# A change to a kernel

A Trainium2 kernel in raw Bass. Each change is traced through the code before it is run; then its result is given, and at the end why.

## The inputs

From the reference program:

~~~python
kernel_name = 'mk_gnn_resnorm_d1_gnn_r8_4d5555'
~~~

The reference program's inputs, by name, type and shape:

~~~text
x: float32 [12500, 128]
src: int32 [200000]
dst: int32 [200000]
edge_type_9: int32 [200000]
L0_gnn_W_msg: float32 [128, 128]
L0_gnn_b_msg: float32 [128]
L0_gnn_edge_embed: float32 [9, 128]
L0_gnn_W_ih: float32 [384, 128]
L0_gnn_W_hh: float32 [384, 128]
L0_gnn_b_ih: float32 [384]
L0_gnn_b_hh: float32 [384]
~~~

## The kernel

This version passes the check below. Parts that the changes do not touch are left out, as marked.

~~~python
import math
import concourse.bass as bass
from concourse import mybir
from contextlib import ExitStack
N, H, E, NT = 12500, 128, 200000, 9
P = 128
G = 4
TILES = 1564
ND = 3328
BN = 256
FB = 128
RUN = 16
NQ = ND // FB
CB0 = ND // BN
MOST = 4
HI = 98
HT = NT + 1
HC = HT + HI
TAIL = N - (HI - 1) * P
SPREAD = math.sqrt(E * math.sqrt(ND / N) * (1 - math.sqrt(ND / N)))
T0 = int((E * math.sqrt(ND / N) - 4.5 * SPREAD) // (G * P)) * G
TC = int((E * math.sqrt(ND / N) + 4.5 * SPREAD) // P) + 2
NG = TILES - T0
GROUPS = NG // G
EP = TILES * P
W = 96
NB = 3
RING = 17
OB = 4
KB = 3 * OB
ROUNDS = TILES // RING
GP = 256
R = 4 * BN
NBLK = (N + BN - 1) // BN
ACC = N + 100
DUMP = N
ND2 = 2 * NT
TW = (G - 1) * ND2 + P
BIAS = (32, 64)
EPS = 1e-5
MARGIN = 100.0
PARTS = 49
XU = 4
UNITS = -(-HI // XU)
PRE = UNITS + 2
LEAD = 4
REST = 8
AHEAD = 3
SWITCH = 22
FIRST = 4
STEPS = (3, 4)
READY = 10
SHIFT = 5
TURN_AT = (15, 18)
SUM_AT = 21
XS = 3 * HI * H // 2
BW = HC * FB // 2
F32 = mybir.dt.float32
BF16 = mybir.dt.bfloat16
F16 = mybir.dt.float16
F32R = mybir.dt.float32r
I32 = mybir.dt.int32
U16 = mybir.dt.uint16
ALU = mybir.AluOpType
ACT = mybir.ActivationFunctionType
AX = mybir.AxisListType.X
ET = mybir.EngineType
def place(rank):
    return N * (rank / E) ** 2
def width(g):
    r = min(E, T0 * P + 512 * (g + 1))
    nodes = 512 * 2.0 * N * r / (E * E)
    return min(W, 4 * math.ceil((nodes + 7.0 * math.sqrt(512.0) * nodes / 512 + 4) / 4))
def tiles_for(n, m):
    mean = E * (math.sqrt((n + m) / N) - math.sqrt(n / N))
    return math.ceil((mean + 5.5 * math.sqrt(mean) + 1) / P)
def windows_of(run):
    out, n = [], run * RUN
    while n < (run + 1) * RUN:
        m = max([1] + [k for k in range(2, MOST + 1) if n % RUN + k <= RUN and tiles_for(n, k) == 1])
        out.append((n, m, tiles_for(n, m)))
        n += m
    return out
def even_blocks():
    work = {r: sum(t for _, _, t in windows_of(r)) for r in range(ND // RUN)}
    blocks = [[] for _ in range(NQ)]
    for r in sorted(work, key=lambda r: -work[r]):
        room = [b for b in blocks if len(b) < FB // RUN]
        min(room, key=lambda b: sum(work[k] for k in b)).append(r)
    blocks.sort(key=lambda b: sum(work[k] for k in b))
    return [r for b in blocks[:1] + blocks[:0:-1] for r in b]
RUNS = even_blocks()
NODES = [r * RUN + k for r in RUNS for k in range(RUN)]
PLACE = {n: i for i, n in enumerate(NODES)}
DS = [(n, m, k, tiles) for r in RUNS for n, m, tiles in windows_of(r) for k in range(tiles)]
SLOTS_N = len(DS)
J = -(-SLOTS_N // P)
PIECES = [(0, 4), (4, 8), (8, J)]
TURNS = [(a, min(a + 4, J)) for a in range(0, J, 4)]
BANKS = ND // MOST
def pieces(e):
    n, m, _, _ = DS[e]
    out, d = [], 0
    while d < m:
        b, held = divmod(PLACE[n] + d, MOST)
        w = min(m - d, MOST - held)
        out.append((b, held, d, w))
        d += w
    return out
BANK_LAST = {b: e for e in range(SLOTS_N) for b, _, _, _ in pieces(e)}
def slot_table():
    thr = [float(n) for n, _, _, _ in DS] + [0.0] * (J * P - SLOTS_N)
    off = [float(P * k) for _, _, k, _ in DS] + [0.0] * (J * P - SLOTS_N)
    end = [float(n + m) if k == t - 1 else -1.0 for n, m, k, t in DS] + [-1.0] * (J * P - SLOTS_N)
    keys = [n * HC for n in thr]
    return [[t[j * P + p] for t in (thr, off, end, keys) for j in range(J)] for p in range(P)]
STAGES = ("cn", "hh", "su", "rz", "t2", "th", "yt", "bn", "sd", "ln")
SLOTS = (("cn",), ("hh",), ("su", "rz"), ("t2", "th", "zero"), ("yt",), (), ("bn",), ("sd",), ("ln",))
def dense_units():
    units = []
    for q in range(NQ + 1):
        own = [("B", i) for i, d in enumerate(DS) if PLACE[d[0]] // FB == q]
        parts = [("F", q - 1, f) for f in range(PARTS)] if q else []
        dve = sum(0.33 + 0.026 * DS[u[1]][1] for u in own)
        pe = sum(0.03 + 0.045 * DS[u[1]][1] for u in own) + 0.35 * len(parts)
        mixed = sorted([((k + 0.5) / len(own), u) for k, u in enumerate(own)] +
                       [((k + 0.5) / PARTS, u) for k, u in enumerate(parts)])
        span = max(dve / 0.67, pe / 0.70)
        units += [(span / len(mixed), u) for _, u in mixed]
        if q:
            units.append((0.0, ("C", q - 1)))
    return units
def schedule():
    units = dense_units()
    total = sum(w for w, _ in units)
    items, lb, ub, low, clear = [], [], [], ND, ND + R
    first, main = list(range(CB0)), list(range(CB0, NBLK))
    done, spent, active, late, added, ahead = 0, 0.0, [], None, 0, None
    def pick(g, top):
        if first and added >= 2 * (first[0] + 1):
            return first.pop(0)
        if main and (g >= GROUPS or top - MARGIN >= BN * (main[0] + 1)):
            return main.pop(0)
        return None
    def step(g, top):
        nonlocal done, low, clear
        out = []
        for a in list(active):
            slot = a.pop(0)
            for it in slot:
                if it[0] == "zero":
                    clear = max(clear, BN * (it[2] + 1) + R)
            out += slot
            if not a:
                active.remove(a)
        if late is None:
            free = not active
        else:
            free = len(active) < 2 and (not active or len(SLOTS) - len(active[-1]) >= SHIFT - 1)
        b = pick(g, top) if free else None
        if b is not None:
            slots = [[(s, done, b) for s in slot if (s != "zero" or b >= CB0) and (s != "cn" or done != ahead)]
                     for slot in SLOTS]
            if b >= CB0:
# ... lines 165 to 198 left out
        late = done
# ... lines 200 to 202 left out
ITEMS, LB, UB, LATE = schedule()
WG = [width(g) for g in range(GROUPS)]
ORDER = [it[2] for it in ITEMS if it[0] == "hh"]
POS = {b: i for i, b in enumerate(ORDER)}
STORES = [BN // RUN if b < CB0 else 2 if b == NBLK - 1 else 1 for b in ORDER]
def stored(i):
    return 16 * sum(STORES[i % 2:i + 1:2])
def updates_before():
    n, start, out = 0, 0, {}
    for it in ITEMS:
        if it[0] in ("G", "end"):
            start = n
        if it[0] in ("cn", "su"):
            out[(it[0], it[1])] = start
        out[it] = n
        if it[0] == "wrap":
            start = n + 2
        n += {"GA": 1, "zero": 1, "wrap": 2}.get(it[0], 0)
    return out
BEFORE = updates_before()
def table_of(i, slow):
    return 0 if not slow and ORDER[i] < CB0 else 1
def counted(i, slow):
    return sum(table_of(j, slow) for j in range(i + 1))
def last_count(i, slow):
    return max([j + 1 for j in range(i) if table_of(j, slow)], default=0)
def gnn_kernel(nc, x, xT, xN, srcT, dstT, typT, dstG, dstC, dstS, dstB, rec, srcA, typA, dstE, low, table, masks,
               wmsg, bmsg, embT, wihT, whhT, bih, bhh, out):
    ctx = ExitStack()
    with ctx:
        def sb(name, shape, dt=F32):
            return ctx.enter_context(nc.sbuf_tensor(name, shape, dt))
        def pb(name, shape):
            return ctx.enter_context(nc.psum_tensor(name, shape, F32))
        def sem(name):
            return ctx.enter_context(nc.semaphore(name))
        mem = sb("mem", [P, XS + 2 * (R + W) + 2 * BW])
        xs = mem[:, 0:XS].bitcast(BF16).rearrange("p (h c f) -> p h c f", c=3, h=HI)
        ring = mem[:, XS:XS + 2 * (R + W)].rearrange("p (a n) -> p a n", a=2)
        bw = [mem[:, XS + 2 * (R + W) + k * BW:XS + 2 * (R + W) + (k + 1) * BW] for k in range(2)]
        Bb = [b.bitcast(F16).rearrange("p (h d) -> p h d", h=HC) for b in bw]
# ... lines 244 to 249 left out
        def early(n):
            at[0] += n
            assert at[0] <= BW
            return bw[0][:, at[0] - n:at[0]]
# ... lines 254 to 268 left out
        fineI = words[:, 0:J * P].bitcast(I32).rearrange("p (j e) -> p j e", j=J)
        one = sb("one", [P, 1])
        gbI = sb("gbI", [1, GROUPS], I32)
        vi = sb("vi", [1, 8])
        flag = sb("flag", [1, 1], I32)
        iota = sb("iota", [P, MOST * HC], F16)
        ident = sb("ident", [P, P])
        nid = sb("nid", [P, P], BF16)
        pid = sb("pid", [P, P], BF16)
        xg = sb("xg", [P, RING, 3 * H], BF16)
        ohs = sb("ohs", [P, AHEAD, G * W])
        lbF = ohs[0:1, :, :].rearrange("p a w -> p (a w)")[:, 0:3 * GROUPS]
        tohb = sb("tohb", [P, AHEAD, TW], BF16)
        ohk = sb("ohk", [P, KB, MOST * HC], BF16)
        junk = ohk[:, :, :].rearrange("p k n -> p (k n)")
        chk = junk[0:1, 0:6 * GROUPS].bitcast(F32)
        ohl = sb("ohl", [P, KB, P], BF16)
        head = ohl[:, :, :].rearrange("p k n -> p (k n)").bitcast(F32)
        tab = head[:, 0:4 * J]
        thr, off, end, keys = (tab[:, k * J:(k + 1) * J] for k in range(4))
        cnt1, cnt2, blkI, recP = (head[:, k * J:(k + 1) * J] for k in range(4, 8))
        blkI, recP = blkI.bitcast(I32), recP.bitcast(I32)
        badc = head[:, 8 * J:9 * J + 2]
        sel = sb("sel", [P, NT - 1 + P], BF16)
        tohs = sb("tohs", [P, ND2])
        spare = sb("spare", [P, 1])
        mm = sb("mm", [P, 2, 2])
        wms = sb("wms", [P, H])
        embs = sb("embs", [P, ND2])
        bmc = sb("bmc", [P, 1])
        mask = sb("mask", [P, 2])
        wih = sb("wih", [P, 3 * H])
        wihc = sb("wihc", [P, 3 * H])
        whh = sb("whh", [P, 3 * H])
        emw = sb("emw", [P, 4 * H], F32R)
        cnts = sb("cnts", [P, 2, BN], F32R)
        eps = sb("eps", [P, 1])
        xb = sb("xb", [P, 2, BN])
        arena = sb("arena", [P, 8 * BN])
        x1 = arena[:, :].rearrange("p (c n) -> p c n", c=4)
        rz = arena[:, 0:2 * BN].rearrange("p (s n) -> p s n", s=2)
        tn = arena[:, 2 * BN:4 * BN].rearrange("p (a s h) -> p a s h", a=2, s=2)
        y = arena[:, 4 * BN:5 * BN].rearrange("p (s h) -> p s h", s=2)
        spill = sb("spill", [P, BN])
        rows = arena[:, 0:4 * BN].rearrange("p (a g) -> p a g", a=2)
        yos = [t.rearrange("p (s h) -> p s h", s=2) for t in (arena[:, 5 * BN:6 * BN], spill[:, :])]
        den = arena[:, 6 * BN:7 * BN]
        xn = arena[:, 7 * BN:8 * BN].rearrange("p (s h) -> p s h", s=2)
        st = sb("st", [P, 2, 6])
        mv = sb("mv", [P, 2, 2])
        rs = sb("rs", [P, 2])
        sd = sb("sd", [P, 2])
        x_d = nc.dram_tensor("x_split", (N, 3 * H), BF16, kind="Internal").ap()
        g_d = nc.dram_tensor("g_scratch", (2 * GP,), F32, kind="Internal").ap()
        psb = pb("psb", [P, NB, 512])
        psf = pb("psf", [P, 2, 512])
        psg = pb("psg", [P, 512])
        pAB = pb("pAB", [P, 2, 512])
        xbank = [pAB[:, 0, :], pAB[:, 1, :], psf[:, 0, :], psf[:, 1, :]]
        g2 = psg[:, 0:2 * W].rearrange("p (a w) -> p a w", a=2)
        g2s = psg[:, 0:2 * P].rearrange("p (a w) -> p a w", a=2)
        names = ("s_idx s_gl s_dt s_tl s_lb s_w s_io s_id s_d s_mg s_sg s_bg s_fl s_tab s_dc s_so "
                 "s_blk s_ptr s_z s_bad s_sum s_prm s_tm s_te s_cp s_si s_st "
                 "s_bi s_em s_cn s_used s_oh s_grp s_acc s_ok s_kd s_eb s_fd s_toh s_tr s_sl s_main "
                 "s_e18 s_wp s_wc s_xn s_hh s_pm s_rz s_t2 s_n s_y s_mv s_sd s_ln s_xc s_p1 s_xe s_p2 s_xl s_xw s_nid").split()
        S = {n: sem(n) for n in names}
        s_g = [sem(f"s_g{i}") for i in range(RING)]
        s_o = [sem(f"s_o{i}") for i in range(2)]
        s_x = [sem(f"s_x{i}") for i in range(2)]
        s_xd = [sem(f"s_xd{i}") for i in range(4)]
        s_fine = [sem(f"s_fine{i}") for i in range(len(PIECES))]
        s_rec = [sem(f"s_rec{i}") for i in range(len(PIECES))]
        def xg32(slot):
            return xg[:, slot, 0:2 * H].bitcast(F32)
        def onehots(g):
            w = WG[g]
            f = ohs[:, g % AHEAD, 0:G * w]
            halves = f.bitcast(BF16).rearrange("p (g w k) -> p g w k", g=G, k=2)
            return f.rearrange("p (g w) -> p g w", g=G), halves[:, :, :, 1]
        def unit(u):
            return u * XU, min((u + 1) * XU, HI)
        def ring_at(b):
            o = (b * BN - ND) % R
            return slice(o, o + BN)
        def read_flag(engine):
            return nc.values_load(flag[0:1, 0:1], engines=[engine], min_val=0, max_val=100,
                                  skip_runtime_bounds_check_because="a count of violated conditions")
        def store(sp, i):
            b = ORDER[i]
            n0 = b * BN
            yo = yos[i % 2]
            sp.wait_ge(S["s_ln"], i + 1)
            if b < CB0:
                for k in range(BN // RUN):
# ... lines 363 to 371 left out
        def _(sp):
            sp.dma_start(coarseI, dstC.partition_broadcast(P)).then_inc(S["s_dc"], 16)
            def load_x(u):
                if u >= 4:
                    sp.wait_ge(S["s_p1"], u - 3)
                h0, h1 = unit(u)
                full = min(h1, HI - 1)
                sp.dma_start(x1[:, u % 4, 0:(full - h0) * H].rearrange("p (h f) -> p h f", f=H),
                             x[h0 * P:full * P, :].rearrange("(h p) f -> p h f", p=P)).then_inc(s_xd[u % 4], 16)
                if full < h1:
                    sp.dma_start(x1[0:TAIL, u % 4, (full - h0) * H:(h1 - h0) * H],
                                 x[full * P:N, :]).then_inc(s_xd[u % 4], 16)
# ... lines 384 to 396 left out
            def split_out(u):
                h0, h1 = unit(u)
                full = min(h1, HI - 1)
                sp.wait_ge(S["s_xl"], u + 1)
                sp.dma_start(x_d[h0 * P:full * P, :].rearrange("(h p) f -> p h f", p=P),
                             xs[:, h0:full, :, :].rearrange("p h c f -> p h (c f)")).then_inc(S["s_xw"], 16)
                if full < h1:
                    sp.dma_start(x_d[full * P:N, :],
                                 xs[0:TAIL, full, :, :].rearrange("p c f -> p (c f)")).then_inc(S["s_xw"], 16)
            def finish():
                sp.wait_ge(S["s_xl"], UNITS)
                for i, b in enumerate(ORDER):
                    if i > 1:
                        sp.wait_ge(S["s_hh"], i - 1)
                    sp.dma_start(xb[:, i % 2, :], xT[:, b * BN:(b + 1) * BN]).then_inc(s_x[i % 2], 16)
                    if i:
                        sp.wait_ge(S["s_y"], i)
                    sp.dma_start(xn[:, :, :], xN[b]).then_inc(S["s_xn"], 16)
                    if i > 1:
                        store(sp, i - 2)
# ... lines 417 to 427 left out
        def _(pool):
            pool.iota(iota[:, :], [[1, MOST * HC]], base=0, channel_multiplier=0,
                      allow_small_or_imprecise_dtypes=True).then_inc(S["s_io"], 1)
            pool.memset(ident[:, :], 0.0).then_inc(S["s_id"], 1)
            pool.wait_ge(S["s_id"], 1)
            pool.affine_select(out=ident[:, :], in_=ident[:, :], compare_op=ALU.not_equal, fill=1.0,
                               base=0, pattern=[[-1, P]], channel_multiplier=1).then_inc(S["s_id"], 1)
            pool.memset(ring[:, :, :], 0.0).then_inc(S["s_z"], 1)
            pool.memset(tohb[:, :, :], 0.0).then_inc(S["s_z"], 1)
            pool.memset(cnts[:, :, :].bitcast(F32), 0.0).then_inc(S["s_z"], 1)
            pool.memset(sel[:, :], 0.0).then_inc(S["s_z"], 1)
            pool.wait_ge(S["s_z"], 4)
            ones = [sel[:, NT - 1:NT], sel[:, ND2 - 1:ND2]] + [cnts[p:p + 1, :, :].bitcast(F32) for p in BIAS]
# ... lines 441 to 443 left out
            pool.wait_ge(S["s_idx"], 16)
            def gather(p, split, idx=idx):
                if p >= RING:
                    pool.wait_ge(S["s_used"], p - RING + 1)
                pool.indirect_dma_start(
                    out=xg[:, p % RING, :] if split else xg32(p % RING), out_offset=None, in_=x_d if split else x,
                    in_offset=bass.IndirectOffsetOnAxis(ap=idx[:, p:p + 1], axis=0),
                ).then_inc(s_g[p % RING], 16)
# ... lines 452 to 469 left out
            with pool.If(bad == 0):
                pool.wait_ge(S["s_xw"], 16 * (UNITS + 1))
                for p in range(SWITCH * G, NG):
                    gather(p, True)
# ... lines 474 to 478 left out
        def _(v):
            cnt = [0]
            def link(ins):
                cnt[0] += 1
                ins.then_inc(S["s_d"], 1)
                v.wait_ge(S["s_d"], cnt[0])
            def more(ins):
                cnt[0] += 1
                ins.then_inc(S["s_d"], 1)
            def settle():
                v.wait_ge(S["s_d"], cnt[0])
            v.wait_ge(S["s_id"], 2)
            v.tensor_scalar(pid[:, :], ident[:, :], 1.0, None, ALU.mult)
            v.tensor_scalar(nid[:, :], ident[:, :], -1.0, None, ALU.mult).then_inc(S["s_nid"], 1)
            more(v.memset(one[:, :], 1.0))
            more(v.memset(eps[:, :], EPS))
# ... lines 495 to 505 left out
            def pointers(k):
                j0, j1 = PIECES[k]
                v.wait_ge(s_fine[k], 16 * (j1 - j0))
                for j in range(j0, j1):
                    more(v.tensor_scalar(junk[:, 0:P], fineI[:, j, :], thr[:, j:j + 1], None, ALU.is_lt, ALU.add,
                                         accum_out=cnt2[:, j:j + 1]))
                    settle()
                c1, c2 = cnt1[:, j0:j1], cnt2[:, j0:j1]
                link(v.scalar_tensor_tensor(out=c2, in0=c1, scalar=float(P), in1=c2, op0=ALU.mult, op1=ALU.add))
                link(v.tensor_tensor(c2, c2, off[:, j0:j1], ALU.add))
                v.tensor_scalar(recP[:, j0:j1], c2, 3.0, None, ALU.mult).then_inc(S["s_ptr"], 1)
            def dense_keys(k):
# ... lines 518 to 530 left out
                more(v.tensor_tensor(key0, base, high, ALU.add))
                v.tensor_tensor(kind0, kind0, base, ALU.add).then_inc(S["s_prm"], 1)
            pointers(0)
            v.wait_ge(S["s_gl"], 16)
            v.tensor_reduce(mm[:, 0, :], gI, AX, ALU.min)
            v.tensor_reduce(mm[:, 1, :], gI, AX, ALU.max).then_inc(S["s_mg"], 1)
            pointers(1)
            v.wait_ge(S["s_tl"], 16)
# ... lines 539 to 557 left out
            g0 = gm[0:1, 0, 0:GROUPS]
            def part(t, k, n):
                return t[:, k * GROUPS:k * GROUPS + n]
            more(v.tensor_tensor(part(chk, 0, GROUPS), gm[0:1, 1, 0:GROUPS], g0, ALU.subtract))
# ... lines 562 to 575 left out
            v.wait_ge(S["s_em"], 16 * 2)
            v.tensor_scalar(embs[:, :], embs[:, :], bmc[:, 0:1], None, ALU.add).then_inc(S["s_e18"], 1)
            v.wait_ge(s_rec[2], 16 * (PIECES[2][1] - PIECES[2][0]))
            v.tensor_tensor(badc[:, 0:J], recI[:, :, P - 1, 1], end, ALU.is_lt).then_inc(S["s_bad"], 1)
# ... lines 580 to 588 left out
            def weights():
                v.wait_ge(S["s_wp"], 1)
                v.wait_ge(S["s_bi"], 16 * 2)
                v.wait_ge(S["s_w"], 16 * 4)
                line, rest = rows[:, 0, :], rows[:, 1, :]
                more(v.tensor_scalar(wihc[:, 0:2 * H], pAB[:, 0, 0:2 * H], 1.0, None, ALU.mult))
                more(v.tensor_scalar(wihc[:, 2 * H:3 * H], pAB[:, 0, 2 * H:3 * H], -1.0, None, ALU.mult))
                more(v.tensor_scalar(whh[:, H:2 * H], whh[:, H:2 * H], -1.0, None, ALU.mult))
                link(v.tensor_tensor(line, line, rest, ALU.add))
                more(v.tensor_scalar(line[0:ND2, 0:3 * H], pAB[0:ND2, 1, 0:3 * H], 1.0, None, ALU.mult))
                link(v.memset(line[0:ND2, 3 * H:4 * H], 0.0))
                link(v.tensor_scalar(line[:, 2 * H:3 * H], line[:, 2 * H:3 * H], -1.0, None, ALU.mult))
                link(v.tensor_scalar(emw[:, :], line, 1.0, None, ALU.mult))
                link(v.tensor_tensor(rest, line, emw[:, :].bitcast(F32), ALU.subtract))
                link(v.tensor_scalar(rest, rest, mask[:, 1:2], None, ALU.mult))
                v.scalar_tensor_tensor(out=emw[:, :], in0=emw[:, :].bitcast(F32), scalar=mask[:, 0:1], in1=rest,
                                       op0=ALU.mult, op1=ALU.add).then_inc(S["s_wc"], 1)
            def final(kind, i, b, slow, seen):
                n0 = b * BN
                if kind == "cn":
                    if not table_of(i, slow):
                        return
                    if last_count(i, slow):
                        v.wait_ge(S["s_pm"], last_count(i, slow))
                    if not slow:
                        v.wait_ge(S["s_acc"], seen)
                        v.tensor_copy(cnts[0:ND2, 1, :], ring[0:ND2, 1, ring_at(b)]).then_inc(S["s_cn"], 1)
                    elif b >= CB0:
                        v.tensor_copy(cnts[0:ND2, 1, :], whole[0:ND2, 1, n0:n0 + BN]).then_inc(S["s_cn"], 1)
                    else:
                        for k in range(0, BN, RUN):
                            m = NODES[n0 + k]
                            v.tensor_copy(cnts[0:ND2, 1, k:k + RUN], whole[0:ND2, 1, m:m + RUN])
                            v.tensor_copy(den[:, k:k + RUN], whole[:, 0, m:m + RUN])
                        v.drain().then_inc(S["s_cn"], 1)
                elif kind == "t2":
                    v.wait_ge(S["s_rz"], i + 1)
                    v.wait_ge(S["s_pm"], i + 1)
                    link(v.tensor_tensor(tn[:, 0, :, :], pAB[:, :, 3 * H:4 * H], rz[:, :, 0:H], ALU.mult))
                    v.tensor_tensor(tn[:, 1, :, :], tn[:, 0, :, :], pAB[:, :, 0:H], ALU.add).then_inc(S["s_t2"], 1)
                elif kind == "yt":
                    v.wait_ge(S["s_n"], i + 1)
                    v.wait_ge(S["s_xn"], 16 * (i + 1))
                    link(v.tensor_tensor(tn[:, 0, :, :], xn[:, :, :], tn[:, 1, :, :], ALU.subtract))
                    link(v.tensor_tensor(tn[:, 0, :, :], tn[:, 0, :, :], rz[:, :, H:2 * H], ALU.mult))
                    v.scalar_tensor_tensor(out=y[:, :, :], in0=xn[:, :, :], scalar=2.0, in1=tn[:, 0, :, :],
                                           op0=ALU.mult, op1=ALU.subtract).then_inc(S["s_y"], 1)
                elif kind == "bn":
                    v.wait_ge(S["s_y"], i + 1)
                    for s in range(2):
                        more(v.bn_stats(st[:, s, :], y[:, s, :]))
                    for s in range(2):
                        v.wait_ge(S["s_d"], cnt[0] - 1 + s)
                        ins = v.bn_aggr(mv[:, s, :], st[:, s, :])
                    ins.then_inc(S["s_mv"], 1)
                elif kind == "ln":
                    v.wait_ge(S["s_sd"], i + 1)
                    yo = yos[i % 2]
                    if i > 1:
                        v.wait_ge(s_o[i % 2], stored(i - 2))
                    link(v.reciprocal(rs[:, :], sd[:, :]))
                    for s in range(2):
                        ins = v.tensor_scalar(yo[:, s, :], y[:, s, :], mv[:, s, 0:1], rs[:, s:s + 1],
                                              ALU.subtract, ALU.mult)
                    ins.then_inc(S["s_ln"], 1)
                    v.wait_ge(S["s_ln"], i + 1)
                elif kind == "zero":
                    v.wait_ge(S["s_pm"], i + 1)
                    v.wait_ge(S["s_acc"], seen)
                    v.memset(ring[:, :, ring_at(b)], 0.0).then_inc(S["s_acc"], 1)
            linked = cnt[0]
            with v.If(bad == 0):
                settle()
                regs = {}
                def prepare(it):
# ... lines 664 to 674 left out
                    elif it[0] == "B":
# ... lines 676 to 679 left out
                        if a >= KB:
                            v.wait_ge(S["s_kd"], a - KB + len(group))
                        k, m = len(group), max(DS[e][1] for e in group)
                        nodes = ohk[:, a % KB:a % KB + k, 0:m * HC].rearrange("p k (d c) -> p k d c", c=HC)
                        numbers = iota[:, 0:m * HC].rearrange("p (d c) -> p d c", c=HC)
                        def pairs(value, c0, c1):
                            w = (c1 - c0) // 2
                            return v.tensor_tensor(
                                nodes[:, :, :, c0:c1],
                                numbers[:, :, HT:HT + c1 - c0].unsqueeze(1).to_broadcast([P, k, m, c1 - c0]),
                                value[:, a:a + k, :].unsqueeze(2).to_broadcast([P, k, m * w, 2]),
                                ALU.is_equal)
                        pairs(key, HT, HC)
                        pairs(sort, 0, HT)
                        v.tensor_tensor(
                            ohl[:, a % KB:a % KB + k, :].rearrange("p k (c t) -> p k c t", t=2),
                            iota[:, 0:P].rearrange("p (c t) -> p c t", t=2).unsqueeze(1).to_broadcast([P, k, P // 2, 2]),
                            lo[:, a:a + k, :].unsqueeze(2).to_broadcast([P, k, P // 2, 2]),
                            ALU.is_equal).then_inc(S["s_ok"], 1)
                def load_bases(table, at, k, hi):
                    _, vals = nc.values_load_multi_w_load_instructions(
                        table[0:1, at:at + k], engines=[ET.DVE], min_val=0, max_val=hi,
                        skip_runtime_bounds_check_because="the least destination of a group is a node")
                    return vals
                def consume(it):
                    seen = BEFORE[it]
                    if it[0] == "GA":
                        g = it[1]
                        if g % 4 == 0:
                            for j, q in enumerate(load_bases(gbI, g, min(4, GROUPS - g), R - 1)):
                                regs[g + j] = q
                        v.wait_ge(S["s_grp"], g + 1)
                        if seen:
                            v.wait_ge(S["s_acc"], seen)
                        d = ring[:, :, bass.ds(regs[g], WG[g])]
                        v.tensor_tensor(d, d, g2[:, :, 0:WG[g]], ALU.add).then_inc(S["s_acc"], 1)
                    elif it[0] == "wrap":
                        v.wait_ge(S["s_acc"], seen)
                        m = ring[:, :, 0:W]
                        v.tensor_tensor(m, m, ring[:, :, R:R + W], ALU.add).then_inc(S["s_acc"], 1)
                        v.wait_ge(S["s_acc"], seen + 1)
                        v.memset(ring[:, :, R:R + W], 0.0).then_inc(S["s_acc"], 1)
                    elif it[0] == "weights":
                        weights()
                    elif it[0] in STAGES or it[0] == "zero":
                        final(*it, False, BEFORE[(it[0], it[1])] if it[0] == "cn" else seen)
                ahead = {None: [("G", 0)]}
                for kind, back in (("G", AHEAD - 1), ("B", KB // OB - 1)):
                    own = [it for it in ITEMS if it[0] == kind and (kind == "G" or it[1] % OB == 0)]
                    for a, it in enumerate(own):
                        if it != ("G", 0):
                            ahead.setdefault((own[a - back] if kind == "B" else ("GA", own[a - back][1])) if a >= back
                                             else ("G", 0), []).append(it)
                for it in ahead[None]:
                    prepare(it)
                for it in ITEMS:
                    consume(it)
                    for nxt in ahead.get(it, []):
                        prepare(nxt)
            with v.Else():
                cnt[0] = linked
                settle()
                for done in ("s_p1", "s_p2", "s_xe", "s_xl"):
                    v.wait_ge(S[done], UNITS)
                v.wait_ge(S["s_prm"], len(PIECES))
                v.wait_ge(S["s_te"], 3 * len(TURNS))
                link(v.memset(mem[:, 0:2 * ACC], 0.0))
                v.wait_ge(S["s_st"], 16)
                link(v.tensor_scalar(slow_typ, slow_tI, 0.0, float(NT - 1), ALU.max, ALU.min))
                v.drain().then_inc(S["s_sl"], 1)
                with v.Fori(0, ROUNDS) as i:
# ... lines 751 to 773 left out
        def _(pe):
            def split(t):
                if t < UNITS:
                    h0, h1 = unit(t)
                    m = (h1 - h0) * H
                    pe.wait_ge(s_xd[t % 4], 16 * (t // 4 + 1) + (16 if h1 == HI else 0))
                    if t >= 4:
                        pe.wait_ge(S["s_xl"], t - 3)
                    pe.matmul(xbank[t % 4][:, 0:m], ident[:, :], x1[:, t % 4, 0:m], start=True, stop=True,
                              skip_group_check=True)
                    pe.wait_ge(S["s_xc"], t + 1)
                    pe.matmul(xbank[t % 4][:, 0:m], nid[:, :], xs[:, h0:h1, 0, :], start=False,
                              stop=True, skip_group_check=True).then_inc(S["s_p1"], 1)
                if 1 <= t <= UNITS:
                    h0, h1 = unit(t - 1)
                    m = (h1 - h0) * H
                    pe.wait_ge(S["s_xe"], t)
                    pe.matmul(xbank[(t - 1) % 4][:, 0:m], nid[:, :], xs[:, h0:h1, 1, :], start=False,
                              stop=True, skip_group_check=True).then_inc(S["s_p2"], 1)
            pe.wait_ge(S["s_id"], 2)
            pe.wait_ge(S["s_nid"], 1)
            def turn(a):
                j0, j1 = TURNS[a]
                pe.wait_ge(S["s_prm"], min(a, len(PIECES) - 1) + 1)
                for c in range(3):
                    i = 3 * a + c
                    if i >= NB:
                        pe.wait_ge(S["s_te"], i - NB + 1)
                    for j in range(j0, j1):
                        ins = pe.matmul(psb[:, i % NB, (j - j0) * P:(j - j0 + 1) * P], pre[:, c, j, :], pid[:, :],
                                        start=True, stop=True, skip_group_check=True)
                    ins.then_inc(S["s_tm"], 1)
            for t in range(PRE):
                split(t)
                if t in TURN_AT:
                    turn(TURN_AT.index(t))
                if t == SUM_AT:
                    pe.wait_ge(S["s_bad"], 1)
                    pe.matmul(psg[0:1, 2 * P:2 * P + J + 2], one[:, :], badc, start=True, stop=True,
                              skip_group_check=True).then_inc(S["s_sum"], 1)
            for a in range(len(TURN_AT), len(TURNS)):
                turn(a)
            pe.wait_ge(S["s_fl"], 1)
            bad = read_flag(ET.PE)
            def weights():
                pe.wait_ge(S["s_w"], 16 * 4)
                pe.wait_ge(S["s_e18"], 1)
                pe.wait_ge(S["s_xl"], UNITS)
                pe.matmul(pAB[:, 0, 0:3 * H], wms[:, :], wih[:, :], start=True, stop=True, skip_group_check=True)
                pe.matmul(pAB[0:ND2, 1, 0:3 * H], embs[:, :], wih[:, :], start=True, stop=True,
                          skip_group_check=True).then_inc(S["s_wp"], 1)
            def final(kind, i, b, slow, seen):
                if kind == "hh":
                    if i:
                        pe.wait_ge(S["s_t2"], i)
                    else:
                        pe.wait_ge(S["s_wc"], 1)
                    pe.wait_ge(s_x[i % 2], 16 * (i // 2 + 1))
                    for s in range(2):
                        ins = pe.matmul(pAB[:, s, H:4 * H], xb[:, i % 2, s * P:(s + 1) * P], whh[:, :], start=True, stop=False,
                                        skip_group_check=True)
                    ins.then_inc(S["s_hh"], 1)
                elif kind == "su":
                    if slow:
                        pe.wait_ge(S["s_main"], 1)
                    elif b < CB0:
                        pe.wait_ge(S["s_cp"], 2 * b + 2)
                    else:
                        pe.wait_ge(S["s_acc"], seen)
                    if counted(i, slow):
                        pe.wait_ge(S["s_cn"], counted(i, slow))
                    sums = den if b < CB0 else whole[:, 0, b * BN:(b + 1) * BN] if slow else ring[:, 0, ring_at(b)]
                    for s in range(2):
                        pe.matmul(pAB[:, s, 0:3 * H], sums[:, s * P:(s + 1) * P], wihc[:, :], start=False, stop=False,
                                  skip_group_check=True)
                    for s in range(2):
                        ins = pe.matmul(pAB[:, s, :], cnts[:, table_of(i, slow), s * P:(s + 1) * P], emw[:, :],
                                        start=False, stop=True, skip_group_check=True)
                    ins.then_inc(S["s_pm"], 1)
            with pe.If(bad == 0):
                pe.wait_ge(S["s_id"], 2)
                for it in ITEMS:
                    if it[0] == "G":
# ... lines 857 to 862 left out
                        for j in range(G):
# ... lines 864 to 868 left out
                            else:
                                for c in range(3):
                                    ins = pe.matmul(g2[:, 0, 0:w], xg[:, p % RING, c * H:(c + 1) * H], oh16[:, j, :],
                                                    start=(j == 0 and c == 0), stop=(j == G - 1 and c == 2),
                                                    skip_group_check=True)
                            ins.then_inc(S["s_used"], 1)
                        for j in range(G):
                            ins = pe.matmul(g2[:, 1, 0:w], tohb[:, g % AHEAD, j * ND2:j * ND2 + P], oh16[:, j, :], start=False,
                                            stop=(j == G - 1), skip_group_check=True)
                        ins.then_inc(S["s_grp"], 1)
                    elif it[0] == "B":
                        e = it[1]
                        _, _, k, tiles = DS[e]
                        if e == 0:
                            pe.wait_ge(S["s_te"], 3 * len(TURNS))
                        if e % OB == 0:
                            pe.wait_ge(S["s_ok"], e // OB + 1)
                        for bank, held, d, m in pieces(e):
                            if bank >= NB and held == 0 and k == 0:
                                pe.wait_ge(S["s_eb"], bank - NB + 1)
                            ins = pe.matmul(psb[:, bank % NB, held * HC:(held + m) * HC], ohl[:, e % KB, :],
                                            ohk[:, e % KB, d * HC:(d + m) * HC], start=(k == 0), stop=(k == tiles - 1),
                                            skip_group_check=True)
                        ins.then_inc(S["s_kd"], 1)
                    elif it[0] == "F":
                        _, q, f = it
                        if f == 0:
                            pe.wait_ge(S["s_eb"], (q + 1) * FB // MOST)
                            if q == 0:
                                pe.wait_ge(S["s_xl"], UNITS)
                            elif q >= 2:
                                pe.wait_ge(S["s_cp"], q - 1)
                        for h in range(HI * f // PARTS, HI * (f + 1) // PARTS):
                            kk = P if h < HI - 1 else TAIL
                            for c in range(3):
                                ins = pe.matmul(psf[:, q % 2, 0:FB], xs[0:kk, h, c, :], Bb[q % 2][0:kk, HT + h, :],
                                                start=(h == 0 and c == 0), stop=(h == HI - 1 and c == 2),
                                                skip_group_check=True)
                        if f == PARTS - 1:
                            for t in range(NT):
                                ins = pe.matmul(psf[:, q % 2, FB:2 * FB], sel[:, NT - 1 - t:NT - 1 - t + P], Bb[q % 2][:, t, :], start=False,
                                                stop=(t == NT - 1), skip_group_check=True)
                            ins.then_inc(S["s_fd"], 1)
                    elif it[0] == "weights":
                        weights()
                    elif it[0] in STAGES:
                        final(*it, False, BEFORE[(it[0], it[1])] if it[0] == "su" else 0)
            with pe.Else():
                pe.wait_ge(S["s_id"], 2)
                pe.drain().then_inc(S["s_tr"], 1)
                with pe.Fori(0, ROUNDS) as i:
                    for s in range(RING):
                        t = i * RING + s
                        pe.wait_ge(s_g[s], (i + 1) * 16)
                        pe.wait_ge(S["s_toh"], t + 1)
                        pe.wait_ge(S["s_sl"], t + 1)
                        pe.transpose(g2s[:, 0, :], xg32(s), ident[:, :]).then_inc(S["s_used"], 1)
                        pe.transpose(g2s[0:ND2, 1, :], tohs[:, :], ident[:, :]).then_inc(S["s_tr"], 1)
                weights()
                for i, b in enumerate(ORDER):
                    for s in STAGES:
                        final(s, i, b, True, 0)
        @block.scalar
        def _(act):
            act.dma_start(idx[:, :], srcT).then_inc(S["s_idx"], 16)
            act.dma_start(tab, table).then_inc(S["s_tab"], 16)
            act.dma_start(embs[:, :], embT).then_inc(S["s_em"], 16)
            act.dma_start(bmc[:, :], bmsg).then_inc(S["s_em"], 16)
# ... lines 937 to 939 left out
            act.dma_start(mask[:, :], masks).then_inc(S["s_w"], 16)
            def split(t):
                if t < UNITS:
                    h0, h1 = unit(t)
                    act.wait_ge(s_xd[t % 4], 16 * (t // 4 + 1) + (16 if h1 == HI else 0))
                    act.copy(xs[:, h0:h1, 0, :], x1[:, t % 4, 0:(h1 - h0) * H].rearrange("p (h f) -> p h f", f=H)
                             ).then_inc(S["s_xc"], 1)
                for back, c, done, ready in ((1, 1, "s_xe", "s_p1"), (2, 2, "s_xl", "s_p2")):
                    if back <= t < UNITS + back:
                        h0, h1 = unit(t - back)
                        act.wait_ge(S[ready], t - back + 1)
                        act.copy(xs[:, h0:h1, c, :], xbank[(t - back) % 4][:, 0:(h1 - h0) * H]
                                 .rearrange("p (h f) -> p h f", f=H)).then_inc(S[done], 1)
            def turned(a):
                j0, j1 = TURNS[a]
                cols, n = slice(j0 * P, j1 * P), (j1 - j0) * P
                for c in range(3):
                    i = 3 * a + c
                    act.wait_ge(S["s_tm"], i + 1)
                    act.copy(prm[:, c, cols, :], psb[:, i % NB, 0:n].unsqueeze(2).to_broadcast([P, n, 2])
                             ).then_inc(S["s_te"], 1)
# ... lines 961 to 975 left out
            bad = read_flag(ET.Activation)
            def final(kind, i):
                if kind == "rz":
                    act.wait_ge(S["s_pm"], i + 1)
                    if i:
                        act.wait_ge(S["s_y"], i)
                    act.activation(rz[:, :, :], pAB[:, :, H:3 * H], ACT.Sigmoid).then_inc(S["s_rz"], 1)
                elif kind == "th":
                    act.wait_ge(S["s_t2"], i + 1)
                    act.activation(tn[:, 1, :, :], tn[:, 1, :, :], ACT.Tanh).then_inc(S["s_n"], 1)
                elif kind == "sd":
                    act.wait_ge(S["s_mv"], i + 1)
                    if i:
                        act.wait_ge(S["s_ln"], i)
                    act.activation(sd[:, :], mv[:, :, 1], ACT.Sqrt, bias=eps[:, 0:1]).then_inc(S["s_sd"], 1)
            with act.If(bad == 0):
                for it in ITEMS:
                    if it[0] == "B":
                        e = it[1]
                        for bank, _, _, _ in pieces(e):
                            if BANK_LAST[bank] != e:
                                continue
                            q, n = bank * MOST // FB, bank * MOST % FB
                            act.wait_ge(S["s_kd"], e + 1)
                            if q >= 2 and n == 0:
                                act.wait_ge(S["s_fd"], q - 1)
                            act.copy(Bb[q % 2][:, :, n:n + MOST],
                                     psb[:, bank % NB, 0:MOST * HC].rearrange("p (d h) -> p h d", h=HC)
                                     ).then_inc(S["s_eb"], 1)
                    elif it[0] == "C":
                        q = it[1]
                        o = q % 2 * FB
                        act.wait_ge(S["s_fd"], q + 1)
                        if q >= 2:
                            act.wait_ge(S["s_pm"], POS[q // 2 - 1] + 1)
                        act.copy(cnts[0:ND2, 0, o:o + FB], psf[0:ND2, q % 2, FB:2 * FB])
                        act.copy(den[:, o:o + FB], psf[:, q % 2, 0:FB]).then_inc(S["s_cp"], 1)
                    elif it[0] in STAGES:
                        final(it[0], it[1])
            with act.Else():
                act.dma_start(slow_idx, srcA).then_inc(S["s_si"], 16)
                act.dma_start(slow_tI, typA).then_inc(S["s_st"], 16)
                for i, b in enumerate(ORDER):
                    for s in STAGES:
                        final(s, i)
def kernel(x, src, dst, edge_type_9, L0_gnn_W_msg, L0_gnn_b_msg, L0_gnn_edge_embed, L0_gnn_W_ih,
           L0_gnn_W_hh, L0_gnn_b_ih, L0_gnn_b_hh):
    import numpy as np
    import concourse.bacc as bacc
    from concourse.bass_utils import run_bass_kernel_spmd
    cut = T0 * P
    def lay(a):
        return np.ascontiguousarray(a)
    def turned(a, fill):
        a = np.asarray(a)
        return np.concatenate([a[cut:], np.full(EP - E, fill, a.dtype), a[:cut]])
    def by_tile(a, fill):
        return lay(turned(a, fill).reshape(TILES, P).T)
    def repeated(a, n):
        return np.concatenate([a, np.repeat(a[-1:], n - a.shape[0])])
    x, src, dst, typ = np.asarray(x), np.asarray(src), np.asarray(dst), np.asarray(edge_type_9)
# ... lines 1037 to 1042 left out
    def gates(a, n):
        return np.asarray(a).reshape(3, H, -1)[n].reshape(3 * H, -1).T
    def bias(a, first, blank):
        return lay(np.insert(np.asarray(a).reshape(3, H)[first], blank, 0.0, axis=0).reshape(4 * H))
    def rows(a, fill, part):
        return lay(turned(a, fill)[part].reshape(-1, P).T)
    arrays = {
# ... lines 1050 to 1076 left out
    args = [nc.dram_tensor(f"in_{k}", a.shape, mybir.dt.from_np(a.dtype), kind="ExternalInput").ap()
            for k, a in arrays.items()]
    out = nc.dram_tensor("out_0", (N, H), F32, kind="ExternalOutput").ap()
# ... lines 1080 to 1083 left out
~~~

## The check

Each version is built for the chip and then run in the instruction-level simulator with its race detector on. The run must end, and the outputs must be finite and agree with the reference within bounds. A version can fail by a data race, a semaphore race, a deadlock, NaN or inf, wrong values, a read of memory that it has not written, or a refusal by the build. The simulator fills memory that was never written with NaN and refuses most reads of bytes that still belong to an earlier tile. The race detector takes semaphore waits and drains, with what follows from them, as order. Queue order serves between TensorE's matmuls and transposes, except in the row-tile case below; on another engine it does not order a compute instruction's write after an earlier compute instruction's read, whatever the distance. It also counts as data races, when nothing orders them, two engines on one PSUM bank and 32-partition quadrant, reads included; two matmuls from different row tiles of one tiling mode into one bank and quadrant; and two Pool instructions in which different Q7 cores both read or both write the same 16 partitions, the cores being counted from each operand's start partition. A wait on an engine's compute instruction covers its earlier compute instructions. Most reads of SBUF or PSUM bytes last written under another tensor's name are refused, padding included.

## Change 1, to the kernel above

~~~diff
--- before.py
+++ after.py
@@ -55,6 +55,7 @@
 SUM_AT = 21
 XS = 3 * HI * H // 2
 BW = HC * FB // 2
+TURNED = (4, 9)
 F32 = mybir.dt.float32
 BF16 = mybir.dt.bfloat16
 F16 = mybir.dt.float16
@@ -117,7 +118,7 @@
 STAGES = ("cn", "hh", "su", "rz", "t2", "th", "yt", "bn", "sd", "ln")
 SLOTS = (("cn",), ("hh",), ("su", "rz"), ("t2", "th", "zero"), ("yt",), (), ("bn",), ("sd",), ("ln",))
 def dense_units():
-    units = []
+    units, late = [], []
     for q in range(NQ + 1):
         own = [("B", i) for i, d in enumerate(DS) if PLACE[d[0]] // FB == q]
         parts = [("F", q - 1, f) for f in range(PARTS)] if q else []
@@ -126,10 +127,14 @@
         mixed = sorted([((k + 0.5) / len(own), u) for k, u in enumerate(own)] +
                        [((k + 0.5) / PARTS, u) for k, u in enumerate(parts)])
         span = max(dve / 0.67, pe / 0.70)
-        units += [(span / len(mixed), u) for _, u in mixed]
+        units += [(span / len(mixed), u) for _, u in mixed[:TURNED[0]]] + late[:1]
+        units += [(span / len(mixed), u) for _, u in mixed[TURNED[0]:TURNED[1]]] + late[1:]
+        units += [(span / len(mixed), u) for _, u in mixed[TURNED[1]:]]
+        late = []
         if q:
-            units.append((0.0, ("C", q - 1)))
-    return units
+            units.append((0.0, ("S", q - 1)))
+            late = [(0.0, ("T", q - 1)), (0.0, ("C", q - 1))]
+    return units + late
 def schedule():
     units = dense_units()
     total = sum(w for w, _ in units)
@@ -290,6 +295,7 @@
         blkI, recP = blkI.bitcast(I32), recP.bitcast(I32)
         badc = head[:, 8 * J:9 * J + 2]
         sel = sb("sel", [P, NT - 1 + P], BF16)
+        part = sb("part", [P, 3, H])
         tohs = sb("tohs", [P, ND2])
         spare = sb("spare", [P, 1])
         mm = sb("mm", [P, 2, 2])
@@ -326,11 +332,12 @@
         pAB = pb("pAB", [P, 2, 512])
         xbank = [pAB[:, 0, :], pAB[:, 1, :], psf[:, 0, :], psf[:, 1, :]]
         g2 = psg[:, 0:2 * W].rearrange("p (a w) -> p a w", a=2)
+        sumT = psg[:, 2 * W:2 * W + FB]
         g2s = psg[:, 0:2 * P].rearrange("p (a w) -> p a w", a=2)
         names = ("s_idx s_gl s_dt s_tl s_lb s_w s_io s_id s_d s_mg s_sg s_bg s_fl s_tab s_dc s_so "
                  "s_blk s_ptr s_z s_bad s_sum s_prm s_tm s_te s_cp s_si s_st "
                  "s_bi s_em s_cn s_used s_oh s_grp s_acc s_ok s_kd s_eb s_fd s_toh s_tr s_sl s_main "
-                 "s_e18 s_wp s_wc s_xn s_hh s_pm s_rz s_t2 s_n s_y s_mv s_sd s_ln s_xc s_p1 s_xe s_p2 s_xl s_xw s_nid").split()
+                 "s_e18 s_wp s_wc s_xn s_hh s_pm s_rz s_t2 s_n s_y s_mv s_sd s_ln s_xc s_p1 s_xe s_p2 s_xl s_xw s_nid s_sc s_tt").split()
         S = {n: sem(n) for n in names}
         s_g = [sem(f"s_g{i}") for i in range(RING)]
         s_o = [sem(f"s_o{i}") for i in range(2)]
@@ -900,15 +907,22 @@
                                 pe.wait_ge(S["s_cp"], q - 1)
                         for h in range(HI * f // PARTS, HI * (f + 1) // PARTS):
                             kk = P if h < HI - 1 else TAIL
-                            for c in range(3):
-                                ins = pe.matmul(psf[:, q % 2, 0:FB], xs[0:kk, h, c, :], Bb[q % 2][0:kk, HT + h, :],
-                                                start=(h == 0 and c == 0), stop=(h == HI - 1 and c == 2),
-                                                skip_group_check=True)
+                            pe.matmul(psf[:, q % 2, 0:3 * H], Bb[q % 2][0:kk, HT + h, :],
+                                      xs[0:kk, h, :, :].rearrange("p c f -> p (c f)"),
+                                      start=(h == 0), stop=(h == HI - 1), skip_group_check=True)
                         if f == PARTS - 1:
                             for t in range(NT):
-                                ins = pe.matmul(psf[:, q % 2, FB:2 * FB], sel[:, NT - 1 - t:NT - 1 - t + P], Bb[q % 2][:, t, :], start=False,
+                                ins = pe.matmul(psf[:, q % 2, 3 * H:3 * H + FB], sel[:, NT - 1 - t:NT - 1 - t + P], Bb[q % 2][:, t, :], start=False,
                                                 stop=(t == NT - 1), skip_group_check=True)
                             ins.then_inc(S["s_fd"], 1)
+                    elif it[0] == "T":
+                        q = it[1]
+                        pe.wait_ge(S["s_sc"], q + 1)
+                        if q:
+                            pe.wait_ge(S["s_cp"], q)
+                        for c in range(3):
+                            ins = pe.matmul(sumT, part[:, c, :], ident[:, :], start=(c == 0), stop=(c == 2), skip_group_check=True)
+                        ins.then_inc(S["s_tt"], 1)
                     elif it[0] == "weights":
                         weights()
                     elif it[0] in STAGES:
@@ -1002,14 +1016,18 @@
                             act.copy(Bb[q % 2][:, :, n:n + MOST],
                                      psb[:, bank % NB, 0:MOST * HC].rearrange("p (d h) -> p h d", h=HC)
                                      ).then_inc(S["s_eb"], 1)
+                    elif it[0] == "S":
+                        q = it[1]
+                        act.wait_ge(S["s_fd"], q + 1)
+                        act.copy(part[:, :, :], psf[:, q % 2, 0:3 * H].rearrange("p (c f) -> p c f", c=3)).then_inc(S["s_sc"], 1)
                     elif it[0] == "C":
                         q = it[1]
                         o = q % 2 * FB
-                        act.wait_ge(S["s_fd"], q + 1)
+                        act.wait_ge(S["s_tt"], q + 1)
                         if q >= 2:
                             act.wait_ge(S["s_pm"], POS[q // 2 - 1] + 1)
-                        act.copy(cnts[0:ND2, 0, o:o + FB], psf[0:ND2, q % 2, FB:2 * FB])
-                        act.copy(den[:, o:o + FB], psf[:, q % 2, 0:FB]).then_inc(S["s_cp"], 1)
+                        act.copy(cnts[0:ND2, 0, o:o + FB], psf[0:ND2, q % 2, 3 * H:3 * H + FB])
+                        act.copy(den[:, o:o + FB], sumT).then_inc(S["s_cp"], 1)
                     elif it[0] in STAGES:
                         final(it[0], it[1])
             with act.Else():
~~~

### Trace

1. The hunks, in order.
 - `TURNED = (4, 9)` is a constant.
 - `dense_units` now emits ("S", q-1) at the end of block q, and holds ("T", q-1) and ("C", q-1) as `late`. They go after unit 4 and unit 9 of the next block, or at the end of the list.
 - A new SBUF tensor `part` [P, 3, H] fp32 takes 1536 B per partition.
 - `sumT = psg[:, 2 * W:2 * W + FB]` is columns 192..319 of `psg`.
 - There are two new semaphores, `s_sc` and `s_tt`.
 - PE F: operands are swapped, the output is `psf[:, q % 2, 0:384]`, and the counts move to columns 384..511.
 - PE T: three matmuls write `sumT`.
 - ACT S copies psf to `part`. ACT C waits for `s_tt`, then reads the counts from psf and the sums from `sumT`.

2. Placement of units.
 - For q=0 `late` is empty, so the block has only B units.
 - For q=1 the end adds S(0). For q=2, T(0) follows unit 4 and C(0) follows unit 9.
 - After q=NQ=26, `return units + late` adds T(25) and C(25).
 - Every S has one T and one C, in the order S, T, C. How `schedule` places them among G items is partly left out, but the diff does not change it.

3. F arithmetic.
 - lhsT is `Bb[q % 2][0:kk, HT + h, :]`, [kk, 128], and rhs is [kk, 384], so the output is [128 destinations, 384], and c remains a column block.
 - For h=0, start clears the bank's bits. h=1..96 add. h=97 uses kk=TAIL=12500-97·128=84.
 - The counts at 384..511 use start=False. Their columns were cleared by the h=0 start, so t=0 overwrites and t=1..8 add.
 - 384+128=512 fp32 is exactly one bank. The accumulation is sound.

4. T arithmetic.
 - `part[:, c, :]` as lhsT with `ident` gives feature rows by destination columns, summed over c. That is the [feature, node] layout `den` held before.
 - All operands are fp32, and `ident` was waited for through `s_id`.
 - The three matmuls are adjacent on PE, so no other start falls inside this group.
 - A G group is also emitted whole inside one item, so T's start cannot clear half-finished bits of `g2`.

5. Is `part` overwritten before T reads it?
 - S(q+1) waits `s_fd` ≥ q+2. That increment is on PE after T(q) in issue order, and MATMULs complete in program order.
 - ACT also passed `s_tt` ≥ q+1 in C(q). This is closed twice.
 - The name `part` inside the vector block is a local function, so it does not disturb the tensor used on PE and ACT.

6. psf reuse.
 - F(q) for q≥2 waits `s_cp` ≥ q-1, the copy of C(q-2), which follows S(q-2) on ACT. Both readers of that bank are covered.
 - Can this deadlock? C(q-2) sits at unit 9 of list block q, and F(q) begins in list block q+1. T(q) waits `s_sc` of an earlier S, and `s_cp` ≥ q from an earlier C. C waits `s_pm` as before. The printed order shows no cycle.

7. Is the `psg` bank shared safely between T on PE and GA on DVE?
 - `psg` is [P, 512] fp32, one 2 KiB bank. `g2` is columns 0..191 and `sumT` is columns 192..319, both over all four quadrants.
 - DVE: `v.wait_ge(S["s_grp"], g + 1)`, then `v.tensor_tensor(d, d, g2[:, :, 0:WG[g]], ALU.add)`, incrementing `s_acc`.
 - PE T waits only `s_sc` and, for q>0, `s_cp`. Both come from ACT. Neither `S` nor `C` on ACT waits for the newest GA's `s_acc`.
 - The Trainium skill, in its PSUM page, says that two engines in the same bank and quadrant collide even at disjoint columns, and that the hardware does not arbitrate.

8. Could other PE waits order the GA before T?
 - A B unit with e%4==0 waits `s_ok`, which DVE posts after earlier GAs. But the B one-hots are prepared two B groups ahead: `KB // OB - 1` = 2. So an `s_ok` wait covers only GAs before a point about two groups back.
 - A later G on PE may wait for the old `g2`; its opening lines are left out. That still would not help a T issued after the latest G and before the next.
 - GAs near a T therefore remain uncovered.

9. Now ACT's read of `sumT` against PE's next G.
 - `act.copy(den[:, o:o + FB], sumT).then_inc(S["s_cp"], 1)` reads bank `psg`. PE has moved on after posting `s_tt`.
 - The waits printed on PE before G's writes end with one-hots and used slots; the first lines of the item are left out, and the diff adds none. No `s_cp` wait is added for G.
 - The next `s_cp` waits are T(q+1) and F at f=0.
 - `s_eb` can cover C indirectly, because ACT's later bank copies follow C. But PE waits `bank - NB + 1`, three banks behind, so a G issued within about three banks after C is not covered.

10. How often does that arise?
 - sqrt(3328/12500)≈0.516, so T0=796 and NG=1564-796=768, giving GROUPS=192.
 - There are 26 C items. About seven G per block fall among 49 F units plus that block's B units, roughly one G every sixteen or so units.
 - The lag of three banks (12 nodes) spans several units, B and F mixed. Over 26 blocks some G will follow a C inside the lag.
 - ACT's `sumT` read also meets DVE's `g2` read with no mutual wait. Read against read on one bank counts as well.

11. Space.
 - `part` adds 1536 B per partition. The total cannot be formed, since allocations such as `prm` are left out. Nothing printed shows an overflow.

12. Weighing.
 - The F swap, the transposing sum, `part` reuse and psf reuse all close. The new layout leaves values correct if ordering holds.
 - The unclosed point is `sumT` placed in the bank of `g2`. PE's T writes can overlap DVE's GA reads, and ACT's C reads can overlap PE's G writes and DVE's reads, with no wait joining them.
 - The forecast is a data race by PSUM bank conflict. The unseen space total is a distant second.

Verdict before the run: it fails with a data race (chance of passing: 7 in 100).

### Result

The version failed with a data race.

~~~text
PsumBankConflict: PSUM bank conflict (core 0): PE WRITE(psg) and the earlier DVE READ(psg) both use PSUM bank 5, partitions 0-31, and nothing orders them: the earlier instruction is DVE instruction #316 and engine PE is only synchronized with DVE instructions through #315.
Prior Instruction I-10936 : DVE TensorTensor out=[dt.float32@mem_set:R[DVE_tmp_10941][[34880, 128], [1120, 2], [1, 52]]] in=[dt.float32@mem_set:R[DVE_tmp_10941][[34880, 128], [1120, 2], [1, 52]], dt.float32@psg_set:[[512, 128], [96, 2], [1, 52]]] op=AluOpType.add  update:S[s_acc]++1
Current Instruction I-19885 :  PE Matmult wait:S[s_sc]>=1 out=[dt.float32@psg_set+192:[[512, 128], [1, 128]]] in=[dt.float32@ident_set:[[128, 128], [1, 128]], dt.float32@part_set:[[384, 128], [1, 128]]] start_tensor_calc=True stop_tensor_calc=False tile_size=(128, 128) tile_position=(0, 0) 
~~~

## Trying a fix

Steps 7 and 9 found this: PE's I-19885 writes `sumT` in bank 5 of `psg`, synchronized with DVE only through #315, while DVE #316 reads `g2`. The sum needs a bank DVE never reads; S has already emptied columns 0..127 of its own `psf` bank.

~~~diff
--- before.py
+++ after.py
@@ -333,5 +333,5 @@
         xbank = [pAB[:, 0, :], pAB[:, 1, :], psf[:, 0, :], psf[:, 1, :]]
         g2 = psg[:, 0:2 * W].rearrange("p (a w) -> p a w", a=2)
-        sumT = psg[:, 2 * W:2 * W + FB]
+        sumT = [psf[:, k, 0:FB] for k in range(2)]
         g2s = psg[:, 0:2 * P].rearrange("p (a w) -> p a w", a=2)
         names = ("s_idx s_gl s_dt s_tl s_lb s_w s_io s_id s_d s_mg s_sg s_bg s_fl s_tab s_dc s_so "
@@ -922,5 +922,5 @@
                             pe.wait_ge(S["s_cp"], q)
                         for c in range(3):
-                            ins = pe.matmul(sumT, part[:, c, :], ident[:, :], start=(c == 0), stop=(c == 2), skip_group_check=True)
+                            ins = pe.matmul(sumT[q % 2], part[:, c, :], ident[:, :], start=(c == 0), stop=(c == 2), skip_group_check=True)
                         ins.then_inc(S["s_tt"], 1)
                     elif it[0] == "weights":
@@ -1028,5 +1028,5 @@
                             act.wait_ge(S["s_pm"], POS[q // 2 - 1] + 1)
                         act.copy(cnts[0:ND2, 0, o:o + FB], psf[0:ND2, q % 2, 3 * H:3 * H + FB])
-                        act.copy(den[:, o:o + FB], sumT).then_inc(S["s_cp"], 1)
+                        act.copy(den[:, o:o + FB], sumT[q % 2]).then_inc(S["s_cp"], 1)
                     elif it[0] in STAGES:
                         final(it[0], it[1])
~~~

T(q) follows S(q) through `s_sc`, C(q) follows T(q) through `s_tt`, and F(q+2) waits for C(q) through `s_cp`. F(q+1) uses the other bank. T's start clears bits, so the finished counts in columns 384..511 survive until C copies them. No space is added and `psg` loses its ACT reader. The remaining risk is the later place of C in the left-out part of `schedule`, which could hide a deadlock. Chance of passing: 87 in 100.

The patched version passed the check.

The run bears out that the data race is gone and that no deadlock lay behind it; the version was not run on a chip. The patch cures the fault and keeps S, T and C apart. The try credits step 9 with the reported pair as well, but PE's write against DVE's read is step 7's pair; step 9 is about ACT's read of `sumT`. T's `pe.wait_ge(S["s_cp"], q)` stays. With S, T and C in list order, C(q-1) comes before S(q) on ACT, so T's `s_sc` wait already covers it, before the patch as after. The forecast's doubt about `schedule` rested on left-out lines.

## Why change 1 failed

The deciding rule is in the Trainium skill's PSUM page and in the check: two engines on one bank and quadrant need an order, even at disjoint columns. Before the change the sums never entered `psg`; ACT copied them straight from `psf`, behind `s_fd`. A chip would be harmed whenever the two overlap: the page measured PE writes against VectorE reads raising `PSUM_COLLISION`, with colliding reads mostly returning wrong data.

The trace in hindsight. Step 7 decided it, with the reported pair. Step 8 rightly found that `s_ok` leaves the newest GAs uncovered, and the result settles that.

Step 9 has two false claims. One is "The waits printed on PE before G's writes end with one-hots and used slots": no wait of the fast path's G item is printed, and `s_used` is a count that PE itself posts there. The other is "The next `s_cp` waits are T(q+1) and F at f=0". PE's `su` also runs `pe.wait_ge(S["s_cp"], 2 * b + 2)` for b < CB0 = 13.

The second forecast conflict, ACT's `sumT` read against PE's G or DVE's GA, was not run to a report; the patched version lacks it, since `sumT` now lies in `psf`. That part of step 9, and the frequencies in step 10, rested on G's left-out opening and the partly left-out `schedule`. Recounting 796, 768 and 192 confirms them.

To carry over. When a new accumulator is placed in free columns of a PSUM bank already in use, list every other engine that touches that bank in the same quadrants. For each of its accesses, earlier or later, find the waits or drains, direct or through a third engine, that order it against the new one; disjoint columns do not remove the need.
